# Expert-layer pipeline rework: address-list shifting, share lookup, weight split and small-parameter prefetch

A Trainium2 kernel in raw Bass, reviewed for correctness before it was run.

## The reference

~~~python
import numpy as np
import jax
import jax.numpy as jnp
def _softmax(x, axis=-1):
    return jax.nn.softmax(x, axis=axis)
def _gelu(x):
    return jax.nn.gelu(x, approximate=True)
def _silu(x):
    return jax.nn.silu(x)
def _sigmoid(x):
    return jax.nn.sigmoid(x)
def _layernorm(x, axis=-1, eps=1e-05):
    m = jnp.mean(x, axis=axis, keepdims=True)
    v = jnp.var(x, axis=axis, keepdims=True)
    return (x - m) / jnp.sqrt(v + eps)
def _scatter_add(tgt, idx, src, axis=0):
    return tgt.at[idx].add(src)
def _segment_sum(src, seg, n):
    return jax.ops.segment_sum(src, seg, n)
kernel_name = 'mk_gnn_ffn_d2_gnn_r8_eeffc4'
def setup_inputs(seed: int=0):
    np.random.seed(seed)
    _w = jnp.asarray
    def _rec_inputs():
        import jax
        import jax.numpy as jnp
        _gk = jax.random.key(seed)
        x = -0.0003713 + 1 * jax.random.normal(jax.random.fold_in(_gk, 1), (6250, 256), jnp.float32)
        src = jax.random.randint(jax.random.fold_in(_gk, 2), (100000,), 0, 6250, jnp.int32)
        dst = jnp.minimum((6250 * jax.random.uniform(jax.random.fold_in(_gk, 3), (100000,)) ** 2.0).astype(jnp.int32), 49999)
        _o = jnp.argsort(dst, stable=True)
        src = src[_o]
        dst = dst[_o]
        edge_type_16 = jax.random.randint(jax.random.fold_in(_gk, 13), (100000,), 0, 16, jnp.int32)
        return (x, src, dst, edge_type_16)
    x, src, dst, edge_type_16 = _rec_inputs()
    def _L0_gnn_setup():
        import jax, jax.numpy as jnp
        import numpy as np
        N_NODES = 6250
        N_EDGES = 100000
        HDIM = 256
        NUMRELS = 16
        def _gru_cell(x, h, w_ih, w_hh, b_ih, b_hh):
            gi = x @ w_ih.T + b_ih
            gh = h @ w_hh.T + b_hh
            i_r, i_z, i_n = jnp.split(gi, 3, axis=-1)
            h_r, h_z, h_n = jnp.split(gh, 3, axis=-1)
            r = jax.nn.sigmoid(i_r + h_r)
            z = jax.nn.sigmoid(i_z + h_z)
            n = jnp.tanh(i_n + r * h_n)
            return (1.0 - z) * n + z * h
        key = jax.random.key(seed)
        ks = jax.random.split(key, 9)
        h = jax.random.normal(ks[0], (N_NODES, HDIM), dtype=jnp.float32)
        relvectors = jax.random.normal(ks[1], (NUMRELS, HDIM), dtype=jnp.float32)
        s = 1.0 / np.sqrt(HDIM)
        w_ih = jax.random.uniform(ks[2], (3 * HDIM, HDIM), minval=-s, maxval=s, dtype=jnp.float32)
        w_hh = jax.random.uniform(ks[3], (3 * HDIM, HDIM), minval=-s, maxval=s, dtype=jnp.float32)
        b_ih = jax.random.uniform(ks[4], (3 * HDIM,), minval=-s, maxval=s, dtype=jnp.float32)
        b_hh = jax.random.uniform(ks[5], (3 * HDIM,), minval=-s, maxval=s, dtype=jnp.float32)
        edge_src = jax.random.randint(ks[6], (N_EDGES,), 0, N_NODES, dtype=jnp.int32)
        edge_dst = jax.random.randint(ks[7], (N_EDGES,), 0, N_NODES, dtype=jnp.int32)
        edge_rel = jax.random.randint(ks[8], (N_EDGES,), 0, NUMRELS, dtype=jnp.int32)
        return {'h': h, 'relvectors': relvectors, 'w_ih': w_ih, 'w_hh': w_hh, 'b_ih': b_ih, 'b_hh': b_hh, 'edge_src': edge_src, 'edge_dst': edge_dst, 'edge_rel': edge_rel}
    _L0_gnn_all = _L0_gnn_setup()
    _L0_gnn_in = {k: v for k, v in _L0_gnn_all.items() if k in ('relvectors', 'w_ih', 'w_hh', 'b_ih', 'b_hh')}
    del _L0_gnn_all
    def _L0_ffn_setup():
        import jax, jax.numpy as jnp
        import numpy as np
        B, A = (512, 8)
        IN, OUT = (256, 256)
        SH1, SH2 = (256, 128)
        EH1, EH2 = (128, 64)
        E, TOPK = (4, 2)
        def _shared_mlp(x, W1, b1, W2, b2, W3, b3):
            h = jax.nn.relu(x @ W1 + b1)
            h = jax.nn.relu(h @ W2 + b2)
            return h @ W3 + b3
        def _experts_mlp(x, eW1, eb1, eW2, eb2, eW3, eb3):
            h = jax.nn.relu(jnp.einsum('baf,efh->ebah', x, eW1) + eb1[:, None, None, :])
            h = jax.nn.relu(jnp.einsum('ebah,ehg->ebag', h, eW2) + eb2[:, None, None, :])
            o = jnp.einsum('ebag,ego->ebao', h, eW3) + eb3[:, None, None, :]
            return jnp.moveaxis(o, 0, -1)
        key = jax.random.key(seed)
        ks = jax.random.split(key, 16)
        s = 0.05
        return {'x': jax.random.normal(ks[0], (B, A, IN), jnp.float32), 'sW1': jax.random.normal(ks[1], (IN, SH1), jnp.float32) * s, 'sb1': jnp.zeros((SH1,), jnp.float32), 'sW2': jax.random.normal(ks[2], (SH1, SH2), jnp.float32) * s, 'sb2': jnp.zeros((SH2,), jnp.float32), 'sW3': jax.random.normal(ks[3], (SH2, OUT), jnp.float32) * s, 'sb3': jnp.zeros((OUT,), jnp.float32), 'eW1': jax.random.normal(ks[4], (E, IN, EH1), jnp.float32) * s, 'eb1': jnp.zeros((E, EH1), jnp.float32), 'eW2': jax.random.normal(ks[5], (E, EH1, EH2), jnp.float32) * s, 'eb2': jnp.zeros((E, EH2), jnp.float32), 'eW3': jax.random.normal(ks[6], (E, EH2, OUT), jnp.float32) * s, 'eb3': jnp.zeros((E, OUT), jnp.float32), 'gW': jax.random.normal(ks[7], (IN, E), jnp.float32) * s, 'gb': jnp.zeros((E,), jnp.float32)}
    _L0_ffn_all = _L0_ffn_setup()
    _L0_ffn_in = {k: v for k, v in _L0_ffn_all.items() if k in ('sW1', 'sb1', 'sW2', 'sb2', 'sW3', 'sb3', 'eW1', 'eb1', 'eW2', 'eb2', 'eW3', 'eb3', 'gW', 'gb')}
    del _L0_ffn_all
    def _L1_gnn_setup():
        import jax, jax.numpy as jnp
        import numpy as np
        N_NODES = 12500
        N_EDGES = 200000
        IN_DIM = 256
        OUT_DIM = 256
        key = jax.random.key(seed)
        k1, k2, k3 = jax.random.split(key, 3)
        x = jax.random.normal(k1, (N_NODES, IN_DIM), dtype=jnp.float32)
        limit = 0.1 * np.sqrt(6.0 / (IN_DIM + OUT_DIM))
        W = jax.random.uniform(k2, (OUT_DIM, IN_DIM), dtype=jnp.float32, minval=-limit, maxval=limit)
        b = jnp.zeros((OUT_DIM,), dtype=jnp.float32)
        edge_index = jax.random.randint(k3, (2, N_EDGES), 0, N_NODES, dtype=jnp.int64)
        return {'x': x, 'W': W, 'b': b, 'edge_index': edge_index}
    _L1_gnn_all = _L1_gnn_setup()
    _L1_gnn_in = {k: v for k, v in _L1_gnn_all.items() if k in ('W', 'b')}
    del _L1_gnn_all
    def _L1_ffn_setup():
        import jax, jax.numpy as jnp
        import numpy as np
        TOP_K = 2
        LN_EPS = 1e-05
        key = jax.random.key(seed)
        ks = jax.random.split(key, 8)
        B, S, D, E, H = (16, 1024, 256, 8, 1024)
        x = jax.random.normal(ks[0], (B, S, D), dtype=jnp.float32)
        Wr = jax.random.normal(ks[1], (D, E), dtype=jnp.float32) * 0.1
        br = jnp.zeros((E,), dtype=jnp.float32)
        ln_g = jnp.ones((E, D), dtype=jnp.float32)
        ln_b = jnp.zeros((E, D), dtype=jnp.float32)
        W1 = jax.random.normal(ks[2], (E, D, H), dtype=jnp.float32) * (1.0 / np.sqrt(D))
        b1 = jnp.zeros((E, H), dtype=jnp.float32)
        W2 = jax.random.normal(ks[3], (E, H, D), dtype=jnp.float32) * (1.0 / np.sqrt(H))
        b2 = jnp.zeros((E, D), dtype=jnp.float32)
        return {'x': x, 'Wr': Wr, 'br': br, 'ln_g': ln_g, 'ln_b': ln_b, 'W1': W1, 'b1': b1, 'W2': W2, 'b2': b2}
    _L1_ffn_all = _L1_ffn_setup()
    _L1_ffn_in = {k: v for k, v in _L1_ffn_all.items() if k in ('Wr', 'br', 'ln_g', 'ln_b', 'W1', 'b1', 'W2', 'b2')}
    del _L1_ffn_all
    return {'x': x, 'src': src, 'dst': dst, 'edge_type_16': edge_type_16, 'L0_gnn_relvectors': _L0_gnn_in['relvectors'], 'L0_gnn_w_ih': _L0_gnn_in['w_ih'], 'L0_gnn_w_hh': _L0_gnn_in['w_hh'], 'L0_gnn_b_ih': _L0_gnn_in['b_ih'], 'L0_gnn_b_hh': _L0_gnn_in['b_hh'], 'L0_ffn_sW1': _L0_ffn_in['sW1'], 'L0_ffn_sb1': _L0_ffn_in['sb1'], 'L0_ffn_sW2': _L0_ffn_in['sW2'], 'L0_ffn_sb2': _L0_ffn_in['sb2'], 'L0_ffn_sW3': _L0_ffn_in['sW3'], 'L0_ffn_sb3': _L0_ffn_in['sb3'], 'L0_ffn_eW1': _L0_ffn_in['eW1'], 'L0_ffn_eb1': _L0_ffn_in['eb1'], 'L0_ffn_eW2': _L0_ffn_in['eW2'], 'L0_ffn_eb2': _L0_ffn_in['eb2'], 'L0_ffn_eW3': _L0_ffn_in['eW3'], 'L0_ffn_eb3': _L0_ffn_in['eb3'], 'L0_ffn_gW': _L0_ffn_in['gW'], 'L0_ffn_gb': _L0_ffn_in['gb'], 'L1_gnn_W': _L1_gnn_in['W'], 'L1_gnn_b': _L1_gnn_in['b'], 'L1_ffn_Wr': _L1_ffn_in['Wr'], 'L1_ffn_br': _L1_ffn_in['br'], 'L1_ffn_ln_g': _L1_ffn_in['ln_g'], 'L1_ffn_ln_b': _L1_ffn_in['ln_b'], 'L1_ffn_W1': _L1_ffn_in['W1'], 'L1_ffn_b1': _L1_ffn_in['b1'], 'L1_ffn_W2': _L1_ffn_in['W2'], 'L1_ffn_b2': _L1_ffn_in['b2']}
def reference(x, src, dst, edge_type_16, L0_gnn_relvectors, L0_gnn_w_ih, L0_gnn_w_hh, L0_gnn_b_ih, L0_gnn_b_hh, L0_ffn_sW1, L0_ffn_sb1, L0_ffn_sW2, L0_ffn_sb2, L0_ffn_sW3, L0_ffn_sb3, L0_ffn_eW1, L0_ffn_eb1, L0_ffn_eW2, L0_ffn_eb2, L0_ffn_eW3, L0_ffn_eb3, L0_ffn_gW, L0_ffn_gb, L1_gnn_W, L1_gnn_b, L1_ffn_Wr, L1_ffn_br, L1_ffn_ln_g, L1_ffn_ln_b, L1_ffn_W1, L1_ffn_b1, L1_ffn_W2, L1_ffn_b2):
    import jax
    import jax.numpy as jnp
    def _L0_gnn_ref(h, relvectors, w_ih, w_hh, b_ih, b_hh, edge_src, edge_dst, edge_rel):
        import jax, jax.numpy as jnp
        import numpy as np
        N_NODES = 6250
        N_EDGES = 100000
        HDIM = 256
        NUMRELS = 16
        def _gru_cell(x, h, w_ih, w_hh, b_ih, b_hh):
            gi = x @ w_ih.T + b_ih
            gh = h @ w_hh.T + b_hh
            i_r, i_z, i_n = jnp.split(gi, 3, axis=-1)
            h_r, h_z, h_n = jnp.split(gh, 3, axis=-1)
            r = jax.nn.sigmoid(i_r + h_r)
            z = jax.nn.sigmoid(i_z + h_z)
            n = jnp.tanh(i_n + r * h_n)
            return (1.0 - z) * n + z * h
        msg = h[edge_src] + relvectors[edge_rel]
        red = jax.ops.segment_sum(msg, edge_dst, num_segments=h.shape[0])
        return _gru_cell(red, h, w_ih, w_hh, b_ih, b_hh)
    def _L0_ffn_ref(x, sW1, sb1, sW2, sb2, sW3, sb3, eW1, eb1, eW2, eb2, eW3, eb3, gW, gb):
        import jax, jax.numpy as jnp
        import numpy as np
        B, A = (512, 8)
        IN, OUT = (256, 256)
        SH1, SH2 = (256, 128)
        EH1, EH2 = (128, 64)
        E, TOPK = (4, 2)
        def _shared_mlp(x, W1, b1, W2, b2, W3, b3):
            h = jax.nn.relu(x @ W1 + b1)
            h = jax.nn.relu(h @ W2 + b2)
            return h @ W3 + b3
        def _experts_mlp(x, eW1, eb1, eW2, eb2, eW3, eb3):
            h = jax.nn.relu(jnp.einsum('baf,efh->ebah', x, eW1) + eb1[:, None, None, :])
            h = jax.nn.relu(jnp.einsum('ebah,ehg->ebag', h, eW2) + eb2[:, None, None, :])
            o = jnp.einsum('ebag,ego->ebao', h, eW3) + eb3[:, None, None, :]
            return jnp.moveaxis(o, 0, -1)
        all_out = _experts_mlp(x, eW1, eb1, eW2, eb2, eW3, eb3)
        shared = _shared_mlp(x, sW1, sb1, sW2, sb2, sW3, sb3)
        gates = jax.nn.softmax(x @ gW + gb, axis=-1)
        topv, topi = jax.lax.top_k(gates, TOPK)
        topw = jax.nn.softmax(topv, axis=-1)
        sel = jnp.take_along_axis(all_out, topi[:, :, None, :], axis=-1)
        gated = jnp.sum(sel * topw[:, :, None, :], axis=-1)
        return shared + gated
    def _L1_gnn_ref(x, W, b, edge_index):
        import jax, jax.numpy as jnp
        import numpy as np
        N_NODES = 12500
        N_EDGES = 200000
        IN_DIM = 256
        OUT_DIM = 256
        num_nodes = x.shape[0]
        src, tgt = (edge_index[0], edge_index[1])
        xt = jnp.einsum('ni,oi->no', x, W) + b
        out = jax.ops.segment_sum(xt[src], tgt, num_segments=num_nodes)
        deg = jax.ops.segment_sum(jnp.ones_like(tgt, dtype=x.dtype), tgt, num_segments=num_nodes)
        out = out / (deg + 1.0)[:, None]
        return out
    def _L1_ffn_ref(x, Wr, br, ln_g, ln_b, W1, b1, W2, b2):
        import jax, jax.numpy as jnp
        import numpy as np
        TOP_K = 2
        LN_EPS = 1e-05
        B, S, D = x.shape
        N = B * S
        xt = x.reshape(N, D)
        logits = xt @ Wr + br
        probs = jax.nn.softmax(logits, axis=-1)
        top_p, top_idx = jax.lax.top_k(probs, TOP_K)
        weights = top_p / top_p.sum(axis=-1, keepdims=True)
        mu = xt.mean(axis=-1, keepdims=True)
        var = ((xt - mu) ** 2).mean(axis=-1, keepdims=True)
        xn = (xt - mu) * jax.lax.rsqrt(var + LN_EPS)
        xe = xn[None, :, :] * ln_g[:, None, :] + ln_b[:, None, :]
        h = jax.nn.gelu(jnp.einsum('end,edh->enh', xe, W1) + b1[:, None, :], approximate=False)
        y = jnp.einsum('enh,ehd->end', h, W2) + b2[:, None, :]
        y_tok = jnp.transpose(y, (1, 0, 2))
        sel = jnp.take_along_axis(y_tok, top_idx[:, :, None], axis=1)
        out = (weights[:, :, None] * sel).sum(axis=1)
        return out.reshape(B, S, D)
    edge_index = jnp.stack([src, dst])
    x = x + _L0_gnn_ref(_layernorm(x, axis=-1), L0_gnn_relvectors, L0_gnn_w_ih, L0_gnn_w_hh, L0_gnn_b_ih, L0_gnn_b_hh, src, dst, edge_type_16)
    x = x + _L0_ffn_ref(_layernorm(x, axis=-1)[None], L0_ffn_sW1, L0_ffn_sb1, L0_ffn_sW2, L0_ffn_sb2, L0_ffn_sW3, L0_ffn_sb3, L0_ffn_eW1, L0_ffn_eb1, L0_ffn_eW2, L0_ffn_eb2, L0_ffn_eW3, L0_ffn_eb3, L0_ffn_gW, L0_ffn_gb)[0]
    x = x + _L1_gnn_ref(_layernorm(x, axis=-1), L1_gnn_W, L1_gnn_b, edge_index)
    x = x + _L1_ffn_ref(_layernorm(x, axis=-1)[None], L1_ffn_Wr, L1_ffn_br, L1_ffn_ln_g, L1_ffn_ln_b, L1_ffn_W1, L1_ffn_b1, L1_ffn_W2, L1_ffn_b2)[0]
    return x
_drawn_inputs = setup_inputs
def setup_inputs(seed=0):
    import zlib
    import numpy as np
    out = dict(_drawn_inputs(seed))
    spreads = {'L0_ffn_sb1': (0.0, 0.312),
     'L0_ffn_sb2': (0.0, 0.1),
     'L0_ffn_sb3': (0.0, 0.1),
     'L0_ffn_eb1': (0.0, 0.597),
     'L0_ffn_eb2': (0.0, 0.383),
     'L0_ffn_eb3': (0.0, 0.1),
     'L0_ffn_gb': (0.0, 0.415),
     'L1_gnn_b': (0.0, 0.1),
     'L1_ffn_br': (0.0, 0.1),
     'L1_ffn_ln_g': (1.0, 0.2),
     'L1_ffn_ln_b': (0.0, 0.1),
     'L1_ffn_b1': (0.0, 0.1),
     'L1_ffn_b2': (0.0, 0.1)}
    factors = {'L0_gnn_b_ih': 3.516, 'L0_gnn_b_hh': 4.639}
    for name, (base, spread) in spreads.items():
        noise = np.random.default_rng([zlib.crc32(name.encode()), seed]).standard_normal(out[name].shape)
        drawn = base * np.exp(spread * noise) if base else spread * noise
        out[name] = jnp.asarray(drawn.astype(out[name].dtype))
    for name, factor in factors.items():
        out[name] = (out[name] * factor).astype(out[name].dtype)
    return out
~~~

## The kernel before

This version passed the check below.

Parts that the change does not touch are left out, as marked.

~~~python
from contextlib import ExitStack
import concourse.bass as bass
from concourse import mybir
F32 = mybir.dt.float32
F16 = mybir.dt.float16
FR = mybir.dt.float32r
I32 = mybir.dt.int32
ALU = mybir.AluOpType
ACT = mybir.ActivationFunctionType
AX = mybir.AxisListType.X
ds = bass.ds
P = 128
N = 6250
D = 256
C = D // P
NE = 100000
RELS = 16
NT = (N + P - 1) // P
NPAD = NT * P
GW = 4
GROUPS = NT // GW
SIZES = [1] + [GW] * (GROUPS - 1) + [GW // 2] * 2
LAST = len(SIZES) - 1
W = GW * P
EP, EJ = 112, 7
CHUNKS = EP * EJ
U = 4
M = 8
MH = 8
LANDED = 4
BLOCKS = CHUNKS // U
PASS = -(-(BLOCKS + M) // M) * M
SPAN = 1024
KCOLS = (1 + PASS) * U
PARTS = 2
ROW = PARTS * D
TYPES = 32
SCALE = 2048.0
BIG = float(1 << 20)
EPS = 1e-5
H = 1024
HC = H // P
E0 = 4
G_HIGH, G_ONE, G_LOW, G_AGAIN, G_ROWS = 0, 4, 5, 9, 14
E1 = 8
TT = 256
SUB = TT // P
CAP = NPAD + TT
ECOLS = CAP // P
LCOLS = E1 * ECOLS + SUB
TURN_CREDIT = 3
CREDIT = 1
LOOP = "the loop's bounds and the edge windows keep it inside"
def program(nc, a, out):
    assert NT == GROUPS * GW + 1 and EP * EJ * P >= NE and BLOCKS % LANDED == 0 and BLOCKS % 2 == 0 and M == MH and PASS % M == 0
    def narrow(value, low, high):
        return nc.s_assert_within(value, low, high, skip_runtime_bounds_check_because=LOOP)
    with ExitStack() as ctx:
        def sem(name):
            return ctx.enter_context(nc.semaphore(name))
        def sb(name, shape, dt, where=None):
            return (where or ctx).enter_context(nc.sbuf_tensor(name, shape, dt))
        bank = [ctx.enter_context(nc.psum_tensor(f"bank{i}", [P, 512], F32)) for i in range(8)]
        free_after = nc.dram_tensor("free_after", (NT, PASS), I32).ap()
        table1 = nc.dram_tensor("table1", (NPAD, PARTS * D), F16).ap()
        table2 = nc.dram_tensor("table2", (NPAD, PARTS * D), F16).ap()
        normal = nc.dram_tensor("normal", (NPAD, D), F32).ap()
        totals = nc.dram_tensor("totals", (NPAD + TT, D), F32).ap()
        shares = nc.dram_tensor("shares", (P * P, 1), F32).ap()
# ... lines 70 to 104 left out
        waits_passed = sem("waits_passed")
        def settled(eng):
            eng.sem_inc(waits_passed, 1)
        def halves(w):
            return [(half, 2 * half, min(2, w - 2 * half)) for half in range((w + 1) // 2)]
        class Chain:
            def __init__(self, eng, name, per):
                self.eng, self.sem, self.per = eng, sem(name), per
            def begin(self, round_):
                base = round_ * self.per
                self.base, self.n = base if isinstance(base, int) else self.eng.snap(base), 0
            def link(self, instruction):
                self.n += 1
                instruction.then_inc(self.sem, 1)
                self.eng.wait_ge(self.sem, self.base + self.n)
            def end(self):
                assert self.n <= self.per, self.n
                if self.n < self.per:
# ... lines 123 to 258 left out
        EDGE_LOADS = 9
# ... lines 260 to 749 left out
        S = {n: sem("d_" + n) for n in names}
# ... lines 751 to 761 left out
        def pe_d1(pe, g, w):
# ... lines 763 to 781 left out
            last.then_inc(S["redT_ps"], 1)
            def products(acc, o, terms, begin, end, waits=()):
                steps = [(w_half, m_half, k) for w_, m_ in terms
                         for w_half, m_half in ((w_[0], m_[0]), (w_[1], m_[0]), (w_[0], m_[1])) for k in range(C)]
# ... lines 786 to 854 left out
        def pe_d4(pe, g, w):
# ... lines 856 to 863 left out
            for pair, b in enumerate((1, 0)):
                nc.tensor.matmul(bank[b][:, 0:n], sel[:, pair * P:(pair + 1) * P], gT[:, 0:n],
                                 start=True, stop=True).then_inc(S["spread_ps"], 1)
            def l3(half_of, j, weight, begin, end):
                for half, lo, k in halves(w):
                    for i in range(lo, lo + k):
# ... lines 870 to 1043 left out
        def dve_d4(dve, chain, g, w):
# ... lines 1045 to 1063 left out
            ln_apply(first_tile(g), w).then_inc(S["h2_ready"], 1)
            chain.end()
            if not (isinstance(g, int) and g == LAST):
                dve_low(dve, g + 1, size(g + 1), t_low, t_high, 0, 1, "hT_high", "hT_low")
# ... lines 1068 to 1137 left out
        with nc.Block() as block:
# ... lines 1139 to 1142 left out
            def _(pe):
                pe.sem_inc(q1.used, MH)
                run_graph(lambda g, i: pe_windows(pe, q1, g, i, None),
                          [lambda g, w, f=f: f(pe, g, w) for f in (pe_d1, pe_d2, pe_d3, pe_d4)] + [nothing], pe)
            @block.scalar
            def _(act):
                act.sem_inc(S["hi_done"], CREDIT)
                act.sem_inc(S["lo_done"], CREDIT)
                act.dma_start(spare[:, 0:1], zeros[:, 0:1], allow_slow_non_contiguous=True).then_inc(S["table2_out"], 16)
                run_graph(lambda g, i: act_emptied1(act, g, i),
                          [lambda g, w, f=f: f(act, g, w) for f in (act_d1, act_d2, act_d3, act_d4, act_d5)], act)
                act.wait_ge(S["table2_out"], 16 * (LAST + 2))
            @block.vector
            def _(dve):
                chain = Chain(dve, "layer0_chain", 64)
                for at in (G_ONE, G_AGAIN + E0):
                    nc.vector.memset(gate_rows[:, :, at:at + 1].bitcast(F32), 1.0)
                normalised(dve, 0, 1)
                run_graph(dve_gather(dve, q1, evacuate1),
                          [lambda g, w, f=f: f(dve, chain, g, w) for f in (dve_d1, dve_d2, dve_d3, dve_d4, dve_d5)], dve)
        layer0.close()
        ffn = ctx.enter_context(ExitStack())
        W1 = sb("W1", [P, C, H], F32, ffn)
        W2 = sb("W2", [P, HC, D], F32, ffn)
        W1_high, W1_low = ([sb(f"W1_{n}0", [P, C, H], FR, ffn)] for n in ("high", "low"))
        W2_high, W2_low = ([sb(f"W2_{n}0", [P, HC, D], FR, ffn)] for n in ("high", "low"))
        share_list = sb("share_list", [P, LCOLS], I32, ffn)
        b2 = [sb(f"b2_{b}", [P, D], F32, ffn) for b in range(2)]
        b1 = [sb(f"b1_{b}", [P, HC], F32, ffn) for b in range(2)]
        lng = [sb(f"lng_{b}", [P, 2 * C], F32, ffn) for b in range(2)]
        names = ("raw_loaded small_loaded first_raw_loaded first_small_loaded high_ready weights_ready b2_known xs_loaded xs_turned ys_clear rows_known xe_high "
                 "xe_ready g1_ps gelu_done hid_high hid_ready y_ps y_ready y_out expert_done totals_begun shares_loaded all_out copied_out").split()
        X = {n: sem("x_" + n) for n in names}
        SMALL = 4
        def expert_loads(b, e):
            raw = ((W1[:, :, :], a["L1_ffn_W1"][ds(e, 1), :, :].rearrange("a (c p) h -> p (a c) h", p=P)),
                   (W2[:, :, :], a["L1_ffn_W2"][ds(e, 1), :, :].rearrange("a (c p) h -> p (a c) h", p=P)))
            small = ((b1[b][:, :], a["L1_ffn_b1"][ds(e, 1), :].rearrange("a (c p) -> p (a c)", p=P)),
                     (b2[b][:, :], a["L1_ffn_b2"][ds(e, 1), :].to_broadcast([P, D])),
                     (lng[b][:, 0:C], a["L1_ffn_ln_g"][ds(e, 1), :].rearrange("a (c p) -> p (a c)", p=P)),
                     (lng[b][:, C:2 * C], a["L1_ffn_ln_b"][ds(e, 1), :].rearrange("a (c p) -> p (a c)", p=P)))
            assert len(small) == SMALL
            return raw, small
        def first_expert(e):
            return "first_" if isinstance(e, int) and e == 0 else ""
        def load_raw(eng, e):
            for dst, src in expert_loads(0, e)[0]:
                eng.dma_start(dst, src, allow_slow_non_contiguous=True).then_inc(X[first_expert(e) + "raw_loaded"], 16)
        def load_small(eng, b, e):
            for dst, src in expert_loads(b, e)[1]:
                eng.dma_start(dst, src, allow_slow_non_contiguous=True).then_inc(X[first_expert(e) + "small_loaded"], 16)
        def small_loaded(eng, e):
            eng.wait_ge(X["first_small_loaded"], 16 * SMALL)
            if not first_expert(e):
                eng.wait_ge(X["small_loaded"], e * (16 * SMALL))
        def act_split(act, b, e):
            act.wait_ge(X[first_expert(e) + "raw_loaded"], e * 32 if not first_expert(e) else 32)
            nc.scalar.activation(W1_high[b][:, :, :], W1[:, :, :], ACT.Copy).then_inc(X["high_ready"], 1)
            nc.scalar.activation(W2_high[b][:, :, :], W2[:, :, :], ACT.Copy).then_inc(X["high_ready"], 1)
        def dve_split(dve, b, e):
            dve.wait_ge(X["high_ready"], e * 2 + 1)
            nc.vector.tensor_tensor(W1_low[b][:, :, :], W1[:, :, :], W1_high[b][:, :, :].bitcast(F32),
                                    ALU.subtract).then_inc(X["weights_ready"], 1)
            dve.wait_ge(X["high_ready"], e * 2 + 2)
            nc.vector.tensor_tensor(W2_low[b][:, :, :], W2[:, :, :], W2_high[b][:, :, :].bitcast(F32),
                                    ALU.subtract).then_inc(X["weights_ready"], 1)
        layer1 = ctx.enter_context(ExitStack())
        rows, onehot, spare, stats, mean_var, stdev, rstd = layer_buffers(1, layer1)
        f1 = router_buffers("f1", layer1, E1)
        xnT = sb("xnT", [P, C, W], F32, layer1)
        sums4 = sb("sums4", [P, GW, D], F32, layer1)
        sumsT = sb("sumsT", [P, C, W], F32, layer1)
        gcn_b = sb("gcn_b", [P, D], F32, layer1)
        filled = sb("filled", [P, NT], F32, layer1)
        chosen = sb("chosen", [P, GW, E1], F32, layer1)
        rank = sb("rank", [P, GW, E1], F32, layer1)
        total = sb("total", [P, GW, E1], F32, layer1)
        region = sb("region", [P, E1], F32, layer1)
        count = sb("count", [P, E1], F32, layer1)
        pos_f = sb("pos_f", [P, GW, 2], F32, layer1)
        pos = sb("pos", [P, 2 * GW], I32, layer1)
        high = sb("high", [P, 2 * GW], I32, layer1)
        high_f = sb("high_f", [P, 2 * GW], F32, layer1)
        low_f = sb("low_f", [P, 2 * GW], F32, layer1)
        place_f = sb("place_f", [P, NT * 2], F32, layer1)
        xn = sb("xn", [P, GW, D], F32, layer1)
        iota_cols = sb("iota_cols", [P, LCOLS], F32, layer1)
        spare_to = sb("spare_to", [P, LCOLS], F32, layer1)
        lowhot = sb("lowhot", [P, 2 * GW, P], F32, layer1)
        highhot = sb("highhot", [P, 2 * GW, LCOLS - SUB], F32, layer1)
        q2 = Gather("g2", table2, False)
        names = ("gcn_b_loaded filled_ready sumsT_ps sumsT_sb gcn_ps var std xn_ready xnT_ps xnT_sb logit_ps lg_ready ex_ready chosen_ready rank_ps "
                 "cols_ready spares_ready xn_out lists_hot listed high_out shares_ready shares_out").split()
        R = {n: sem("r_" + n) for n in names}
        def pe_e0(pe, g, w):
# ... lines 1238 to 1271 left out
        def pe_e3(pe, g, w):
            first, last_ = isinstance(g, int) and g == 0, isinstance(g, int) and g == LAST
            for k in range(2 * w):
                pe.wait_ge(R["lists_hot"], first_window(g) * 2 + k + 1)
                nc.tensor.matmul(bank[3][:, 0:LCOLS - SUB], lowhot[:, k, :], highhot[:, k, :],
                                 start=first and k == 0, stop=last_ and k == 2 * w - 1,
                                 skip_group_check=True).then_inc(R["listed"], 1)
# ... lines 1279 to 1294 left out
        def dve_e1(dve, chain, g, w):
            if isinstance(g, int) and g == 0:
                dve_split(dve, 0, 0)
            chain.begin(g)
            if isinstance(g, int) and g == 0:
                dve.wait_ge(R["gcn_b_loaded"], 16)
# ... lines 1301 to 1332 left out
        def dve_e3(dve, chain, g, w):
# ... lines 1334 to 1354 left out
            for k in range(2 * w):
                nc.vector.tensor_scalar(lowhot[:, k, :], iota_row[:, :], low_f[:, k:k + 1], None, ALU.is_equal)
                nc.vector.tensor_scalar(highhot[:, k, :], iota_cols[:, 0:LCOLS - SUB], high_f[:, k:k + 1],
                                        place_f[:, ds(first_tile(g) * 2 + k, 1)], ALU.is_equal,
                                        ALU.mult).then_inc(R["lists_hot"], 1)
            chain.end()
        def evacuate2(dve, g, i):
            t = first_window(g) + i
# ... lines 1363 to 1374 left out
        with nc.Block() as block:
            @block.sync
            def _(sp):
                sp.dma_start(totals[NPAD:NPAD + TT, :].rearrange("(s p) d -> p s d", p=P),
                             zeros[:, :].unsqueeze(1).to_broadcast([P, SUB, D])).then_inc(X["totals_begun"], 16)
                sp.wait_ge(q2.done, NT)
                for g in range(LAST + 1):
                    t, w = first_tile(g), size(g)
                    sp.wait_ge(R["xn_ready"], g + 1)
                    sp.dma_start(totals[t * P:(t + w) * P, :].rearrange("(t p) d -> p t d", p=P),
                                 x_cols(t, w).rearrange("p (t d) -> p t d", d=D)).then_inc(X["totals_begun"], 16)
                sp.wait_ge(R["shares_ready"], 2 * (LAST + 1))
                sp.dma_start(shares[:, :].rearrange("(p k) o -> p (k o)", p=P),
                             row_wt[:, :]).then_inc(R["shares_out"], 16)
            @block.gpsimd
            def _(pool):
                nc.gpsimd.iota(from_list[:, :], pattern=[[1, LCOLS]], base=0,
                               channel_multiplier=0).then_inc(R["cols_ready"], 1)
                nc.gpsimd.iota(to_list[:, :], pattern=[[0, LCOLS // SUB], [1, SUB]], base=NPAD,
                               channel_multiplier=SUB).then_inc(R["spares_ready"], 1)
                pool_chunks(pool, q2, 3)
            @block.tensor
            def _(pe):
                pe.sem_inc(q2.used, MH)
                steps = [lambda g, w: pe_e0(pe, g, w), lambda g, w: pe_e1(pe, g, w), lambda g, w: pe_e2(pe, g, w), lambda g, w: pe_e3(pe, g, w), nothing]
                run_graph(lambda g, i: pe_windows(pe, q2, g, i, BANKS2), steps, pe)
            @block.scalar
            def _(act):
                act.dma_start(gcn_b[:, :], a["L1_gnn_b"].rearrange("(j p) -> j p", j=1).to_broadcast([P, D]),
                              allow_slow_non_contiguous=True).then_inc(R["gcn_b_loaded"], 16)
                load_raw(act, 0)
                load_small(act, 0, 0)
                act_split(act, 0, 0)
                run_graph(lambda g, i: act_high_out(act, g, i), [lambda g, w: act_e0(act, g, w), lambda g, w: act_e1(act, g, w),
                                              nothing, nothing, nothing], act)
                act.wait_ge(R["xn_out"], 16 * (LAST + 1))
            @block.vector
            def _(dve):
                start = Chain(dve, "count_chain", 32)
                start.begin(0)
                start.link(nc.vector.memset(row_wt[:, 2 * NT:P], 0.0))
                nc.vector.tensor_scalar(filled[:, :], inv_deg[:, :], -1.0, 1.0, ALU.mult,
# ... lines 1417 to 1422 left out
                nc.vector.tensor_copy(place_f[:, :], place[:, :]).then_inc(R["cols_ready"], 1)
                start.link(nc.vector.tensor_copy(spare_to[:, :], to_list[:, :]))
                chain = Chain(dve, "layer1_chain", 64)
                run_graph(dve_gather(dve, q2, evacuate2),
                          [lambda g, w, f=f: f(dve, chain, g, w) for f in (dve_e1, dve_e2, dve_e3)] + [nothing, nothing], dve)
                listed = bank[3][:, 0:LCOLS - SUB]
                all_, empty = slice(0, LCOLS - SUB), slice(LCOLS - SUB, LCOLS)
                dve.wait_ge(R["listed"], 2 * NT)
                nc.vector.tensor_copy(to_list[:, empty], spare_to[:, empty])
                nc.vector.memset(from_list[:, empty], 0)
                start.link(nc.vector.tensor_scalar(share_list[:, all_], listed, 1.0, 0.0, ALU.subtract, ALU.max))
                nc.vector.scalar_tensor_tensor(spare_to[:, all_], listed, 0.0, spare_to[:, all_], ALU.is_equal, ALU.mult)
                start.link(nc.vector.tensor_scalar(to_list[:, all_], share_list[:, all_], P - 2, P.bit_length() - 2,
                                                   ALU.bitwise_and, ALU.logical_shift_left))
                start.link(nc.vector.scalar_tensor_tensor(from_list[:, all_], share_list[:, all_], P.bit_length() - 1,
                                                          to_list[:, all_], ALU.logical_shift_right, ALU.bitwise_or))
                nc.vector.tensor_tensor(to_list[:, all_], from_list[:, all_], spare_to[:, all_], ALU.add)
                rows_i, tiles_i = lists[0:1, 0:E1], lists[0:1, E1:2 * E1]
                start.link(nc.vector.tensor_tensor(rows_i, count[0:1, :], region[0:1, :], ALU.subtract))
                start.link(nc.vector.tensor_scalar(tiles_i, rows_i, float(TT - 1), float(2 * TT), ALU.add, ALU.max))
                start.link(nc.vector.tensor_single_scalar(tiles_i, tiles_i, TT.bit_length() - 1, ALU.arith_shift_right))
                start.link(nc.vector.memset(lists[0:1, 2 * E1:2 * E1 + 1], 0))
                for e in range(E1):
                    start.link(nc.vector.tensor_tensor(lists[0:1, 2 * E1 + e + 1:2 * E1 + e + 2],
                                                       lists[0:1, 2 * E1 + e:2 * E1 + e + 1],
                                                       lists[0:1, E1 + e:E1 + e + 1], ALU.add))
        layer1.close()
        for halves_, name, shape in ((W1_high, "W1_high1", [P, C, H]), (W1_low, "W1_low1", [P, C, H]),
                                     (W2_high, "W2_high1", [P, HC, D]), (W2_low, "W2_low1", [P, HC, D])):
            halves_.append(sb(name, shape, FR, ffn))
        xs = sb("xs", [P, SUB, D], F32, ffn)
        ys = sb("ys", [P, SUB, D], F32, ffn)
        rows_of, to_new, to_mid, to_old = (sb(name, [P, SUB], I32, ffn) for name in
                                           ("rows_of", "to_new", "to_mid", "to_old"))
        xe = sb("xe", [P, C, TT], F32, ffn)
        xe_high, xe_low = (sb(f"xe_{n}", [P, C, TT], FR, ffn) for n in ("high", "low"))
        hid = sb("hid", [P, HC, TT], F32, ffn)
        hid_high, hid_low = (sb(f"hid_{n}", [P, HC, TT], FR, ffn) for n in ("high", "low"))
        b2_of_tile = sb("b2_of_tile", [P, SUB, D], F32, ffn)
        shares_of, share, share_of_tile = (sb(name, [P, SUB], dt, ffn) for name, dt in
                                           (("shares_of", I32), ("share", F32), ("share_of_tile", F32)))
        PAIRS = HC // 2
        KNOWN = SUB + 1
        def copied_out(eng, first, last):
            eng.wait_ge(X["all_out"], 1)
            for r0 in range(first, last, W):
                r1 = min(r0 + W, last)
                k = GW if r1 - r0 == W else 1
                eng.dma_start(out[r0:r1, :].rearrange("(p k) d -> p (k d)", k=k),
                              totals[r0:r1, :].rearrange("(p k) d -> p (k d)", k=k)).then_inc(X["copied_out"], 16)
        def expert_tiles(eng, body, before_expert=None, after_first_tile=None, after_expert=None):
            with eng.Fori(0, E1 // 2) as pair:
                for b in range(2):
# ... lines 1476 to 1479 left out
                    first = eng.value_load(lists[0:1, ds(e + 2 * E1, 1)], min_val=0, max_val=E1 * (NPAD // TT + 1))
                    begin = 0
                    if after_first_tile:
                        body(b, e, 0, first)
                        after_first_tile(b, e, pair)
                        begin = 1
                    with eng.Fori(begin, tiles) as j:
                        body(b, e, j, eng.snap(first + j))
                    if after_expert:
# ... lines 1489 to 1491 left out
        def weights_ready(eng):
            return lambda b, e, pair: eng.wait_ge(X["weights_ready"], e * 2 + 2)
        def expert_ready(eng):
            def ready(b, e, pair):
# ... lines 1496 to 1498 left out
            return ready
        def unless_last(eng, b, pair, step):
            if b == 0:
                step()
            else:
                with eng.If(pair < E1 // 2 - 1):
                    step()
        with nc.Block() as block:
            @block.sync
            def _(sp):
                sp.sem_inc(X["small_loaded"], CREDIT)
                load_raw(sp, 1)
                with sp.Fori(0, E1 // 2) as pair:
                    for b in range(2):
                        e = pair * 2 + b
                        sp.wait_ge(X["expert_done"], e + CREDIT)
                        settled(sp)
                        def next_small():
                            sp.wait_ge(X["weights_ready"], e * 2 + 4)
                            settled(sp)
                            load_small(sp, 1 - b, narrow(e + 1, 1, E1 - 1))
                        unless_last(sp, b, pair, next_small)
                        with sp.If(pair < E1 // 2 - 1):
                            load_raw(sp, narrow(e + 2, 2, E1 - 1))
                copied_out(sp, 0, GROUPS // 2 * W)
                sp.wait_ge(X["copied_out"], 16 * (GROUPS + 1))
            @block.gpsimd
            def _(pool):
                nc.gpsimd.memset(ys[:, :, :], 0.0).then_inc(X["ys_clear"], 1)
                shift = Chain(pool, "to_chain", 3)
                shift.begin(0)
                nc.gpsimd.tensor_copy(to_new[:, :], to_list[:, LCOLS - SUB:LCOLS])
                shift.link(nc.gpsimd.tensor_copy(to_mid[:, :], to_list[:, LCOLS - SUB:LCOLS]))
                shift.end()
                pool.wait_ge(X["ys_clear"], 1)
                def shift_to(n, at):
                    shift.begin(n + 1)
                    pool.wait_ge(X["y_ready"], n * SUB + 1)
                    settled(pool)
                    for newer, older in ((to_mid[:, :], to_old), (to_new[:, :], to_mid), (to_list[:, at], to_new)):
                        shift.link(nc.gpsimd.tensor_copy(older[:, :], newer))
                        settled(pool)
                def load(n, at):
                    pool.wait_ge(X["xs_turned"], n + CREDIT)
                    settled(pool)
                    nc.gpsimd.tensor_copy(rows_of[:, :], from_list[:, at]).then_inc(X["rows_known"], 1)
                    pool.wait_ge(X["rows_known"], n * 2 + 1)
                    settled(pool)
                    for s in range(SUB):
                        nc.gpsimd.indirect_dma_start(
                            out=xs[:, s, :], out_offset=None, in_=normal,
                            in_offset=bass.IndirectOffsetOnAxis(rows_of[:, s:s + 1], axis=0)).then_inc(X["xs_loaded"], 16)
                def store(n):
                    for s in range(SUB):
                        pool.wait_ge(X["y_ready"], n * SUB + s + 1)
                        settled(pool)
                        nc.gpsimd.indirect_dma_start(
                            out=totals, out_offset=bass.IndirectOffsetOnAxis(to_old[:, s:s + 1], axis=0),
                            in_=ys[:, s, :], in_offset=None, compute_op=ALU.add).then_inc(X["y_out"], 16)
                def load_shares(n, at):
                    pool.wait_ge(X["b2_known"], n * KNOWN + KNOWN)
                    settled(pool)
                    nc.gpsimd.tensor_copy(shares_of[:, :], share_list[:, at]).then_inc(X["rows_known"], 1)
                    pool.wait_ge(X["rows_known"], n * 2 + 2)
                    settled(pool)
                    for s in range(SUB):
                        nc.gpsimd.indirect_dma_start(
                            out=share[:, s:s + 1], out_offset=None, in_=shares,
                            in_offset=bass.IndirectOffsetOnAxis(shares_of[:, s:s + 1], axis=0)).then_inc(X["shares_loaded"], 16)
                def tile(b, e, j, n):
                    at = ds(narrow(pool.snap(e * ECOLS + j * SUB), 0, LCOLS - SUB), SUB)
                    load(n, at)
                    shift_to(n, at)
                    store(n)
                    load_shares(n, at)
                pool.wait_ge(X["totals_begun"], 16 * (LAST + 2))
                pool.wait_ge(R["shares_out"], 16)
                expert_tiles(pool, tile)
                n = all_tiles(pool)
                last_at = slice(LCOLS - SUB, LCOLS)
                load(n, last_at)
                shift_to(n, last_at)
                store(n)
                shift_to(n + 1, last_at)
                store(n + 1)
                pool.wait_ge(X["y_out"], n * (16 * SUB) + 2 * 16 * SUB)
                pool.sem_inc(X["all_out"], 1)
                pool.wait_ge(X["xs_loaded"], n * (16 * SUB) + 16 * SUB)
            @block.tensor
            def _(pe):
                def turn_tile(n):
                    pe.wait_ge(X["xs_loaded"], n * (16 * SUB) + 16 * SUB)
                    for c in range(C):
                        for s in range(SUB):
                            o = c * TT + s * P
                            last = nc.tensor.transpose(bank[0][:, o:o + P], xs[:, s, c * P:(c + 1) * P],
                                                       ident[:, :])
                    last.then_inc(X["xs_turned"], 1)
                def halves_product(acc, weights_, moving, start, stop):
                    w_high, w_low = weights_
                    m_high, m_low = moving
                    nc.tensor.matmul(acc, w_high, m_high, start=start, stop=False)
                    nc.tensor.matmul(acc, w_high, m_low, start=False, stop=False)
                    return nc.tensor.matmul(acc, w_low, m_high, start=False, stop=stop)
                def tile(b, e, j, n):
                    pe.wait_ge(X["xe_ready"], n + 1)
                    for hc in range(HC):
                        if hc % 2 == 0:
                            pe.wait_ge(X["gelu_done"], n * HC + hc + 2)
                        o = (hc % 2) * TT
                        for c in range(C):
# ... lines 1610 to 1613 left out
                        if hc % 2 == 1:
                            last.then_inc(X["g1_ps"], 1)
                    turn_tile(n + 1)
                    pe.wait_ge(X["y_ready"], n * SUB + 2 * SUB)
                    for hc in range(HC):
                        if hc % 2 == 0:
                            pe.wait_ge(X["hid_ready"], n * PAIRS + hc // 2 + 1)
                        for s in range(SUB):
                            tokens = slice(s * P, (s + 1) * P)
                            last = halves_product(bank[5 + s][:, 0:D], (hid_high[:, hc, tokens], hid_low[:, hc, tokens]),
                                                  (W2_high[b][:, hc, :], W2_low[b][:, hc, :]), hc == 0, hc == HC - 1)
                    last.then_inc(X["y_ps"], 1)
                def expert_end(b, e, pair):
                    nc.tensor.matmul(bank[7][:, 0:P], zeros[:, 0:P], zeros[:, 0:P], start=True,
                                     stop=True).then_inc(X["expert_done"], 1)
                for s in range(SUB):
                    last = nc.tensor.matmul(bank[5 + s][:, 0:D], zeros[:, 0:P], zeros[:, 0:D], start=True, stop=True)
                last.then_inc(X["y_ps"], 1)
                pe.sem_inc(X["xs_turned"], CREDIT)
                pe.sem_inc(X["expert_done"], CREDIT)
                turn_tile(0)
                expert_tiles(pe, tile, weights_ready(pe), None, expert_end)
            @block.scalar
            def _(act):
                act.sem_inc(X["gelu_done"], HC)
                def tile(b, e, j, n):
                    for pair in range(PAIRS):
                        act.wait_ge(X["g1_ps"], n * PAIRS + pair + 1)
                        for hc in (2 * pair, 2 * pair + 1):
                            o = (hc % 2) * TT
                            nc.scalar.activation(hid[:, hc, :], bank[1 + pair][:, o:o + TT], ACT.Gelu,
                                                 bias=b1[b][:, hc:hc + 1]).then_inc(X["gelu_done"], 1)
                        act.wait_ge(X["gelu_done"], n * HC + HC + 2 * pair + 2)
                        both = slice(2 * pair, 2 * pair + 2)
                        nc.scalar.activation(hid_high[:, both, :], hid[:, both, :], ACT.Copy).then_inc(X["hid_high"], 1)
                expert_tiles(act, tile, expert_ready(act), lambda b, e, pair: unless_last(
                    act, b, pair, lambda: act_split(act, 1 - b, e + 1)))
                copied_out(act, GROUPS // 2 * W, N)
            @block.vector
            def _(dve):
                def results_out(n):
                    dve.wait_ge(X["y_ps"], n + 1)
                    dve.wait_ge(X["y_out"], n * (16 * SUB) + 16 * SUB)
                    dve.wait_ge(X["b2_known"], n * KNOWN + KNOWN)
                    for s in range(SUB):
                        nc.vector.scalar_tensor_tensor(ys[:, s, :], bank[5 + s][:, 0:D], share_of_tile[:, s:s + 1],
                                                       b2_of_tile[:, s, :], ALU.mult, ALU.add).then_inc(X["y_ready"], 1)
                def tile(b, e, j, n):
                    dve.wait_ge(X["xs_turned"], CREDIT + n + 1)
# ... lines 1663 to 1669 left out
                    nc.vector.tensor_tensor(xe_low[:, :, :], xe[:, :, :], xe_high[:, :, :].bitcast(F32),
                                            ALU.subtract).then_inc(X["xe_ready"], 1)
                    results_out(n)
                    dve.wait_ge(X["y_ready"], n * SUB + 2 * SUB)
                    dve.wait_ge(X["shares_loaded"], n * (16 * SUB) + 16 * SUB)
                    for s in range(SUB):
                        nc.vector.tensor_scalar(b2_of_tile[:, s, :], b2[b][:, :], share[:, s:s + 1], None,
                                                ALU.mult).then_inc(X["b2_known"], 1)
                    nc.vector.tensor_copy(share_of_tile[:, :], share[:, :]).then_inc(X["b2_known"], 1)
                    for pair in range(PAIRS):
                        dve.wait_ge(X["hid_high"], n * PAIRS + pair + 1)
                        both = slice(2 * pair, 2 * pair + 2)
                        nc.vector.tensor_tensor(hid_low[:, both, :], hid[:, both, :], hid_high[:, both, :].bitcast(F32),
                                                ALU.subtract).then_inc(X["hid_ready"], 1)
                dve.sem_inc(X["y_ready"], SUB)
                nc.vector.memset(b2_of_tile[:, :, :], 0.0).then_inc(X["b2_known"], KNOWN - 1)
                nc.vector.memset(share_of_tile[:, :], 0.0).then_inc(X["b2_known"], 1)
                expert_tiles(dve, tile, expert_ready(dve), lambda b, e, pair: unless_last(
                    dve, b, pair, lambda: dve_split(dve, 1 - b, e + 1)))
                n = all_tiles(dve)
                results_out(n)
        ffn.close()
_INS = ["x", "src", "dst", "edge_type_16", "L0_gnn_relvectors", "L0_gnn_w_ih", "L0_gnn_w_hh", "L0_gnn_b_ih",
        "L0_gnn_b_hh", "L0_ffn_sW1", "L0_ffn_sb1", "L0_ffn_sW2", "L0_ffn_sb2", "L0_ffn_sW3", "L0_ffn_sb3",
        "L0_ffn_eW1", "L0_ffn_eb1", "L0_ffn_eW2", "L0_ffn_eb2", "L0_ffn_eW3", "L0_ffn_eb3", "L0_ffn_gW",
        "L0_ffn_gb", "L1_gnn_W", "L1_gnn_b", "L1_ffn_Wr", "L1_ffn_br", "L1_ffn_ln_g", "L1_ffn_ln_b",
        "L1_ffn_W1", "L1_ffn_b1", "L1_ffn_W2", "L1_ffn_b2"]
def kernel(**inputs):
    import numpy as _np
    import concourse.bacc as _bacc
    from concourse import mybir as _mybir
    from concourse.bass_utils import run_bass_kernel_spmd as _run
    nc = _bacc.Bacc("TRN2", target_bir_lowering=False, num_devices=1)
    arrays, args = {}, {}
    for name in _INS:
        v = _np.ascontiguousarray(inputs[name])
        arrays[f"in_{name}_dram"] = v
        args[name] = nc.dram_tensor(f"in_{name}_dram", v.shape, _mybir.dt.from_np(v.dtype), kind="ExternalInput").ap()
    out = nc.dram_tensor("out_0_dram", (N, D), _mybir.dt.float32, kind="ExternalOutput").ap()
# ... lines 1709 to 1712 left out
~~~

## The change

The change shortens the serial work per token tile and per expert in the final mixture-of-experts block. The three destination-row buffers become one `to_rows` tile, so one GpSimd copy shifts two generations. That shift and the share-index copy move to where GpSimd would otherwise be waiting. The Vector engine's low-half weight split is cut in two, one part after the first tile and one at the end of the expert. The sync engine now prefetches the next expert's biases and norm parameters as soon as their buffers are free.

~~~diff
--- before.py
+++ after.py
@@ -1170,9 +1170,9 @@
         b2 = [sb(f"b2_{b}", [P, D], F32, ffn) for b in range(2)]
         b1 = [sb(f"b1_{b}", [P, HC], F32, ffn) for b in range(2)]
         lng = [sb(f"lng_{b}", [P, 2 * C], F32, ffn) for b in range(2)]
         names = ("raw_loaded small_loaded first_raw_loaded first_small_loaded high_ready weights_ready b2_known xs_loaded xs_turned ys_clear rows_known xe_high "
-                 "xe_ready g1_ps gelu_done hid_high hid_ready y_ps y_ready y_out expert_done totals_begun shares_loaded all_out copied_out").split()
+                 "xe_ready g1_ps gelu_done hid_high hid_ready y_ps y_ready y_out expert_done totals_begun shares_loaded shares_known to_shifted to_copied all_out copied_out").split()
         X = {n: sem("x_" + n) for n in names}
         SMALL = 4
         def expert_loads(b, e):
             raw = ((W1[:, :, :], a["L1_ffn_W1"][ds(e, 1), :, :].rearrange("a (c p) h -> p (a c) h", p=P)),
@@ -1199,11 +1199,15 @@
             act.wait_ge(X[first_expert(e) + "raw_loaded"], e * 32 if not first_expert(e) else 32)
             nc.scalar.activation(W1_high[b][:, :, :], W1[:, :, :], ACT.Copy).then_inc(X["high_ready"], 1)
             nc.scalar.activation(W2_high[b][:, :, :], W2[:, :, :], ACT.Copy).then_inc(X["high_ready"], 1)
         def dve_split(dve, b, e):
+            dve_split1(dve, b, e)
+            dve_split2(dve, b, e)
+        def dve_split1(dve, b, e):
             dve.wait_ge(X["high_ready"], e * 2 + 1)
             nc.vector.tensor_tensor(W1_low[b][:, :, :], W1[:, :, :], W1_high[b][:, :, :].bitcast(F32),
                                     ALU.subtract).then_inc(X["weights_ready"], 1)
+        def dve_split2(dve, b, e):
             dve.wait_ge(X["high_ready"], e * 2 + 2)
             nc.vector.tensor_tensor(W2_low[b][:, :, :], W2[:, :, :], W2_high[b][:, :, :].bitcast(F32),
                                     ALU.subtract).then_inc(X["weights_ready"], 1)
         layer1 = ctx.enter_context(ExitStack())
@@ -1451,10 +1455,11 @@
                                      (W2_high, "W2_high1", [P, HC, D]), (W2_low, "W2_low1", [P, HC, D])):
             halves_.append(sb(name, shape, FR, ffn))
         xs = sb("xs", [P, SUB, D], F32, ffn)
         ys = sb("ys", [P, SUB, D], F32, ffn)
-        rows_of, to_new, to_mid, to_old = (sb(name, [P, SUB], I32, ffn) for name in
-                                           ("rows_of", "to_new", "to_mid", "to_old"))
+        rows_of = sb("rows_of", [P, SUB], I32, ffn)
+        to_rows = sb("to_rows", [P, 3 * SUB], I32, ffn)
+        to_old, to_new = to_rows[:, 0:SUB], to_rows[:, 2 * SUB:3 * SUB]
         xe = sb("xe", [P, C, TT], F32, ffn)
         xe_high, xe_low = (sb(f"xe_{n}", [P, C, TT], FR, ffn) for n in ("high", "low"))
         hid = sb("hid", [P, HC, TT], F32, ffn)
         hid_high, hid_low = (sb(f"hid_{n}", [P, HC, TT], FR, ffn) for n in ("high", "low"))
@@ -1513,74 +1518,79 @@
                         e = pair * 2 + b
                         sp.wait_ge(X["expert_done"], e + CREDIT)
                         settled(sp)
                         def next_small():
+                            load_small(sp, 1 - b, narrow(e + 1, 1, E1 - 1))
                             sp.wait_ge(X["weights_ready"], e * 2 + 4)
                             settled(sp)
-                            load_small(sp, 1 - b, narrow(e + 1, 1, E1 - 1))
                         unless_last(sp, b, pair, next_small)
                         with sp.If(pair < E1 // 2 - 1):
                             load_raw(sp, narrow(e + 2, 2, E1 - 1))
                 copied_out(sp, 0, GROUPS // 2 * W)
                 sp.wait_ge(X["copied_out"], 16 * (GROUPS + 1))
             @block.gpsimd
             def _(pool):
                 nc.gpsimd.memset(ys[:, :, :], 0.0).then_inc(X["ys_clear"], 1)
-                shift = Chain(pool, "to_chain", 3)
-                shift.begin(0)
-                nc.gpsimd.tensor_copy(to_new[:, :], to_list[:, LCOLS - SUB:LCOLS])
-                shift.link(nc.gpsimd.tensor_copy(to_mid[:, :], to_list[:, LCOLS - SUB:LCOLS]))
-                shift.end()
+                for at_start in (to_rows[:, SUB:2 * SUB], to_new):
+                    nc.gpsimd.tensor_copy(at_start, to_list[:, LCOLS - SUB:LCOLS]).then_inc(X["to_copied"], 1)
                 pool.wait_ge(X["ys_clear"], 1)
-                def shift_to(n, at):
-                    shift.begin(n + 1)
-                    pool.wait_ge(X["y_ready"], n * SUB + 1)
+                pool.wait_ge(X["to_copied"], 2)
+                def shift_to(n):
+                    pool.wait_ge(X["to_copied"], n + 2)
                     settled(pool)
-                    for newer, older in ((to_mid[:, :], to_old), (to_new[:, :], to_mid), (to_list[:, at], to_new)):
-                        shift.link(nc.gpsimd.tensor_copy(older[:, :], newer))
-                        settled(pool)
+                    pool.wait_ge(X["y_out"], n * (16 * SUB))
+                    settled(pool)
+                    nc.gpsimd.tensor_copy(to_rows[:, 0:2 * SUB], to_rows[:, SUB:3 * SUB]).then_inc(X["to_shifted"], 1)
                 def load(n, at):
                     pool.wait_ge(X["xs_turned"], n + CREDIT)
                     settled(pool)
                     nc.gpsimd.tensor_copy(rows_of[:, :], from_list[:, at]).then_inc(X["rows_known"], 1)
-                    pool.wait_ge(X["rows_known"], n * 2 + 1)
+                    shift_to(n)
+                    pool.wait_ge(X["rows_known"], n + 1)
                     settled(pool)
                     for s in range(SUB):
                         nc.gpsimd.indirect_dma_start(
                             out=xs[:, s, :], out_offset=None, in_=normal,
                             in_offset=bass.IndirectOffsetOnAxis(rows_of[:, s:s + 1], axis=0)).then_inc(X["xs_loaded"], 16)
+                    pool.wait_ge(X["to_shifted"], n + 1)
+                    settled(pool)
+                    nc.gpsimd.tensor_copy(to_new, to_list[:, at]).then_inc(X["to_copied"], 1)
+                def next_shares(n, at):
+                    pool.wait_ge(X["shares_loaded"], n * (16 * SUB))
+                    settled(pool)
+                    nc.gpsimd.tensor_copy(shares_of[:, :], share_list[:, at]).then_inc(X["shares_known"], 1)
                 def store(n):
                     for s in range(SUB):
                         pool.wait_ge(X["y_ready"], n * SUB + s + 1)
                         settled(pool)
                         nc.gpsimd.indirect_dma_start(
                             out=totals, out_offset=bass.IndirectOffsetOnAxis(to_old[:, s:s + 1], axis=0),
                             in_=ys[:, s, :], in_offset=None, compute_op=ALU.add).then_inc(X["y_out"], 16)
-                def load_shares(n, at):
+                def load_shares(n):
                     pool.wait_ge(X["b2_known"], n * KNOWN + KNOWN)
                     settled(pool)
-                    nc.gpsimd.tensor_copy(shares_of[:, :], share_list[:, at]).then_inc(X["rows_known"], 1)
-                    pool.wait_ge(X["rows_known"], n * 2 + 2)
+                    pool.wait_ge(X["shares_known"], n + 1)
                     settled(pool)
                     for s in range(SUB):
                         nc.gpsimd.indirect_dma_start(
                             out=share[:, s:s + 1], out_offset=None, in_=shares,
                             in_offset=bass.IndirectOffsetOnAxis(shares_of[:, s:s + 1], axis=0)).then_inc(X["shares_loaded"], 16)
                 def tile(b, e, j, n):
                     at = ds(narrow(pool.snap(e * ECOLS + j * SUB), 0, LCOLS - SUB), SUB)
                     load(n, at)
-                    shift_to(n, at)
+                    next_shares(n, at)
                     store(n)
-                    load_shares(n, at)
+                    load_shares(n)
                 pool.wait_ge(X["totals_begun"], 16 * (LAST + 2))
                 pool.wait_ge(R["shares_out"], 16)
                 expert_tiles(pool, tile)
                 n = all_tiles(pool)
                 last_at = slice(LCOLS - SUB, LCOLS)
                 load(n, last_at)
-                shift_to(n, last_at)
                 store(n)
-                shift_to(n + 1, last_at)
+                shift_to(n + 1)
+                pool.wait_ge(X["to_shifted"], n + 2)
+                settled(pool)
                 store(n + 1)
                 pool.wait_ge(X["y_out"], n * (16 * SUB) + 2 * 16 * SUB)
                 pool.sem_inc(X["all_out"], 1)
                 pool.wait_ge(X["xs_loaded"], n * (16 * SUB) + 16 * SUB)
@@ -1684,9 +1694,10 @@
                 dve.sem_inc(X["y_ready"], SUB)
                 nc.vector.memset(b2_of_tile[:, :, :], 0.0).then_inc(X["b2_known"], KNOWN - 1)
                 nc.vector.memset(share_of_tile[:, :], 0.0).then_inc(X["b2_known"], 1)
                 expert_tiles(dve, tile, expert_ready(dve), lambda b, e, pair: unless_last(
-                    dve, b, pair, lambda: dve_split(dve, 1 - b, e + 1)))
+                    dve, b, pair, lambda: dve_split1(dve, 1 - b, e + 1)), lambda b, e, pair: unless_last(
+                    dve, b, pair, lambda: dve_split2(dve, 1 - b, e + 1)))
                 n = all_tiles(dve)
                 results_out(n)
         ffn.close()
 _INS = ["x", "src", "dst", "edge_type_16", "L0_gnn_relvectors", "L0_gnn_w_ih", "L0_gnn_w_hh", "L0_gnn_b_ih",
~~~

## The check

The check is the build for the chip, then a run in the instruction-level simulator with its race detector on. The run must end, and the outputs must be finite and agree with the reference within bounds. The ways it can end:

A. it passes
B. a data race: two accesses to the same memory (SBUF, PSUM or DRAM) that nothing orders, a PSUM bank conflict among them
C. a semaphore race: a wait that different increments can meet, or an increment or clear that is not ordered with a wait and can change what the wait sees
D. deadlock or hang: instructions wait on each other for ever, whether the build finds the cycle, the simulator stops, or the run times out
E. NaN or inf turns up in an output or on the way
F. wrong values: finite, but they differ from the reference by more than the check allows
G. a read of memory that was never written or still holds another tile's data, or an access out of bounds
H. the build refuses the kernel: no space, an operand or instruction that the hardware rules do not allow, or a check of the builder such as low-precision accumulation
I. the chip stops the program with an error

## The review, before the run

**Row-list shift.** Two initial copies bring `to_copied` to 2. Each `load(n)` adds one, so `shift_to(n)` waiting for `n + 2` is exact on every trip. The shift overwrites `to_old` only after `y_out >= n*32`. By then the pool queue has issued exactly 32n increments, so `store(n-1)` has finished reading.

`to_new` is rewritten only after `to_shifted >= n+1`. `store(n)` follows that same wait. The generations match the old ones: stores 0 and 1 go to the padding rows, store 2 goes to tile 0's rows, and the tail's `shift_to(n + 1)` finds `to_copied = n+3`. Safe.

**Overlapping copy.** Columns 0:4 are written from columns 2:6 in one GpSimd instruction. The destination lies below the source, so an ascending copy is right. The two-port hazard belongs to VectorE. A small build risk remains.

**Share and row indices.** `shares_of` is rewritten after `shares_loaded >= 32n`, when all earlier share DMAs have landed. `shares_known` and `rows_known` each rise once per tile and are waited at `n+1`. Safe. The waits for 0 at n=0 pass at once.

**Weight split.** W1_low and W2_low of buffer 1-b were last read by PE in expert e-1. DVE's first tile of expert e waits for `y_ps`, which covers that. Each expert has at least two tiles. The raw reload still waits for `weights_ready >= 2e+4`, after both halves. PE's last tile of expert e needs nothing from `dve_split2`, so there is no cycle.

**Small-parameter buffers.** `load_small` for e+1 now follows only `expert_done >= e + CREDIT`, meaning PE has finished expert e-1. The reads of `b1`, `lng` and `b2` by expert e-1 all precede its last `hid_ready`, which PE consumed. The bytes themselves are safe.

**Small-parameter semaphore: least trust.** ACT and DVE wait for `small_loaded >= e*64`, that is four DMAs of 16 per expert (plus a credit of 1).

The old order placed `sp.wait_ge(X["weights_ready"], e * 2 + 4)` before the load. That value came from a split DVE ran inside expert e, after DVE had waited for expert e's parameters. It also depended on `high_ready` from ACT, which had passed the same wait. So expert e's increments were consumed before expert e+1's were issued.

Both supports are now gone. Take e=1:
- SP issues expert 1's four loads at the start of the block.
- It then waits for `weights_ready >= 4`. This now comes from `dve_split2` at the end of expert 0, before DVE reaches the expert 1 wait.
- It waits for `expert_done >= 2`, which only says that PE finished expert 0.
- It then issues expert 2's four loads on the same semaphore.

Nothing orders the completion of expert 1's loads, or the two waits for 64, before these new increments. Three increments from expert 1 and one from expert 2 give 1+48+16 = 65, which satisfies the wait with one parameter missing. The Trainium skill's DMA page says completion is not FIFO per issuing engine and warns of exactly this when two in-flight DMAs share a semaphore.

In simulated time the earlier loads will have landed long before, so values should be right. A detector that works from ordering should still object. The other DMA semaphores in this block that are waited per tile or per expert keep the strict discipline: `xs_loaded`, `y_out`, `shares_loaded` and `raw_loaded` each issue the next group only after the previous wait. If the simulator treats one queue's completions as ordered, the version passes.

**Other.** The numerics are unchanged. `to_rows` takes the same 24 bytes per partition as the three old buffers. There is a net gain of two semaphores, whose limit cannot be judged from the visible part.

Chances: A 0.34, B 0.05, C 0.47, D 0.04, E 0.01, F 0.02, G 0.01, H 0.05, I 0.01.

Forecast: C.

## The result

The version failed with a semaphore race.

~~~text
SemaphoreRace: SP (I-42050) increments semaphore 191:x_small_loaded from 65 to 81 and is not ordered after Activation (I-45903)'s wait for it >= 65, which can be met by SP (I-42014) (incremented it to 17), SP (I-42019) (incremented it to 33), SP (I-42020) (incremented it to 49), SP (I-42021) (incremented it to 65) and also by SP (I-42019) (incremented it to 33), SP (I-42020) (incremented it to 49), SP (I-42021) (incremented it to 65) and this update: on hardware the wait may pass after either.
~~~

## The repair

A later version passed the same check. Against the failing version:

~~~diff
--- before.py
+++ after.py
@@ -1513,18 +1513,20 @@
             def _(sp):
                 sp.sem_inc(X["small_loaded"], CREDIT)
                 load_raw(sp, 1)
                 with sp.Fori(0, E1 // 2) as pair:
                     for b in range(2):
                         e = pair * 2 + b
                         sp.wait_ge(X["expert_done"], e + CREDIT)
                         settled(sp)
                         def next_small():
+                            sp.wait_ge(X["weights_ready"], e * 2 + 3)
+                            settled(sp)
                             load_small(sp, 1 - b, narrow(e + 1, 1, E1 - 1))
                             sp.wait_ge(X["weights_ready"], e * 2 + 4)
                             settled(sp)
                         unless_last(sp, b, pair, next_small)
                         with sp.If(pair < E1 // 2 - 1):
                             load_raw(sp, narrow(e + 2, 2, E1 - 1))
                 copied_out(sp, 0, GROUPS // 2 * W)
                 sp.wait_ge(X["copied_out"], 16 * (GROUPS + 1))
             @block.gpsimd
~~~

## Why

The fault is in `next_small`. The change moved `load_small(sp, 1 - b, narrow(e + 1, 1, E1 - 1))` above `sp.wait_ge(X["weights_ready"], e * 2 + 4)`. Within a half-trip the only remaining guard ahead of its load is `sp.wait_ge(X["expert_done"], e + CREDIT)`. That protects the bytes of `b1`, `b2` and `lng`, but not the count in `small_loaded`.

The count runs as follows. `sp.sem_inc(X["small_loaded"], CREDIT)` sets it to 1. In the half-trip e=0, SP issues expert 1's four loads, which take it through 17, 33, 49 and 65. The fifth load is the first one for expert 2, issued in half-trip e=1. It is the tool's I-42050, "from 65 to 81".

Before that load SP has passed two waits that bear on it.
- `weights_ready >= 4`: the block enters with 2 from `dve_split(dve, 0, 0)`, and the split of expert 1 during expert 0 brings 4. It rests on ACT's `act_split` of expert 1, which ACT runs after its first tile of expert 0.
- `expert_done >= 2`: the credit plus PE's `expert_end` for expert 0.

Both can hold while ACT has not yet reached `expert_ready` for expert 1. The fifth increment is therefore unordered with that wait. The wait can be met by the four right loads, or by the last three of them plus the new one: 1 + 48 + 16 = 65. The message lists those two sets, and the load that may be missing is I-42014. It is the first of the group, so by the order of `small` it fills `b1`.

Before the change, SP at e=1 waited for `weights_ready >= 6` first. The split of expert 2 supplies that value. DVE and ACT run their parts of it after their first tile of expert 1, so both had already passed the expert 1 wait.

The repair adds `sp.wait_ge(X["weights_ready"], e * 2 + 3)` ahead of the load. At e=1 this is 5, the increment of `dve_split1` for expert 2. DVE makes it after its first tile of expert 1, and only once `high_ready` has reached 5. ACT makes that fifth increment in `act_split` of expert 2, after its own first tile of expert 1. Both waiters are therefore past their wait for expert 1 before the next increments exist.

This is a cure, because it restores the order that makes the count unambiguous. The `settled(sp)` beside it follows the pattern used after other waits; nothing shown tests it apart. The kept wait for `e * 2 + 4` still holds back `load_raw` until both raw tiles have been split.

Nothing else differs in the repair. The `to_rows` shift, `next_shares` and the new semaphores for them stayed as they were and passed. The split into `dve_split1` and `dve_split2` also stayed.

Two things are not settled. The tool prints the wait as `>= 65` where the printed helper gives `e * (16 * SMALL)` = 64. Part of `expert_ready` is left out. On a chip the count can climb by one engine at a time, so there a wait for 64 with the credit of 1 could pass one engine early. No run shows values that actually came out wrong.

## On a chip

It could do harm: ACT or DVE might start expert 1 with one parameter not yet landed, most directly `b1`. The Trainium skill's page "DMA: Bandwidth & Descriptors" reports stale data on trn2 when two DMAs in flight shared one semaphore. Here PE's work on expert 0 would normally lie between the issue of the two groups, so harm looks unlikely, but no chip run is shown.

## The review in hindsight

The review was right. The deciding step was to ask what the moved wait had protected besides the bytes: "So expert e's increments were consumed before expert e+1's were issued." It then checked the two remaining waits at e=1 and saw that neither implies the expert 1 wait has been passed.

Its sum, 1+48+16 = 65, is the alternative set that the tool printed. Keeping byte safety apart from count safety mattered. `expert_done` does settle the first, and stopping there would have led to a pass.

Its main doubt was whether the detector treats one queue's completions as ordered. The run answered that: the detector let the first of five loads issued by SP be still incomplete after the fifth had counted.

## What to carry to other kernels

When a DMA load is moved ahead of a wait, check two things separately: that the buffer is free, and that the issue is ordered after the completion of the previous group's loads on the same semaphore or after every consumer's wait for them. A wait counting several DMAs on one semaphore is in doubt when the next group's increments can begin before that wait has passed. Write the alternative sum with an earlier load missing and the new ones included. If it reaches the threshold, tie the issue to the completion of the previous group's loads or to an event that every waiter produces after its wait, or give each group in flight its own semaphore.
